# A change to a kernel

A Trainium2 kernel in raw Bass. Each change is traced through the code before it is run; then its result is given, and at the end why.

## The inputs

From the reference program:

~~~python
kernel_name = 'mk_seq_postln_d1_jaxref_r8_7f47a7'
~~~

The reference program's inputs, by name, type and shape:

~~~text
L0_attn_x_BSE: float32 [4, 1024, 128]
L0_attn_w_q: float32 [128, 16, 64]
L0_attn_w_k: float32 [128, 16, 64]
L0_attn_w_v: float32 [128, 16, 64]
L0_attn_w_o: float32 [128, 16, 64]
L0_ffn_W_exp: float32 [128, 512]
L0_ffn_b_exp: float32 [512]
L0_ffn_up_weights: float32 [9, 256, 2, 2]
L0_ffn_up_bias: float32 [512]
L0_ffn_down_weights: float32 [9, 256, 2, 2]
L0_ffn_W_con: float32 [512, 128]
L0_ffn_b_con: float32 [128]
L0_ffn_down_bias: float32 [128]
~~~

## The kernel

This version passes the check below. Parts that the changes do not touch are left out, as marked.

~~~python
from contextlib import ExitStack
import concourse.bass as bass
from concourse import mybir
from concourse.alu_op_type import AluOpType as ALU
ACT = mybir.ActivationFunctionType
F32 = mybir.dt.float32
F32R = mybir.dt.float32r
AX_X = mybir.AxisListType.X
P = 128
B, S, D = 4, 1024, 128
H, K = 16, 64
PAIRS = H // 2
UNITS = B * PAIRS
TILES = S // P
CH = 512
CHUNKS = S // CH
TPC = CH // P
HID = 512
HT = HID // P
STAGES = 9
BLOCK_STAGES = 7
# ... lines 22 to 26 left out
START = [max(0, kt * P - qc * CH) for qc, kt in STEPS]
# ... lines 28 to 33 left out
FIRST_OF = [min(s for s in range(NS) if STEPS[s][0] == qc) for qc in range(CHUNKS)]
# ... lines 35 to 42 left out
assert sorted(s % NS for ss in PV_AFTER.values() for s in ss) == list(range(NS))
# ... lines 44 to 47 left out
MAXES += [("max", ((h, qt, part),)) for qt in range(TPC, TILES) for part in range(2) for h in range(2)
# ... lines 49 to 51 left out
FILL[0] = [[], [], [("proj", 1, 0)]]
FILL[1] = [[], [("proj", 0, 1), ("proj", 1, 1)], [("norm", 1)] + MAXES[0:1]]
# ... lines 54 to 61 left out
FILL[10] = [[("mt",)], [("proj", 0, 0)], []]
# ... lines 63 to 66 left out
FILLERS = [(s, place, f) for s in range(NS) for place in range(3) for f in FILL[s][place]]
EARLY = ("proj", 0, 0)
LAST_PROJ = ("proj", 1, 1)
assert sum(f[0] == "max" for _, _, f in FILLERS) == len(MAXES)
STAGE_UNIT = [1 + 5 * n // 3 for n in range(2 * STAGES + 1)]
COMPOSE = {}
for n in range(2 * STAGES):
    for part in range(3):
        unit = STAGE_UNIT[n] + (part == 2 and STAGE_UNIT[n + 1] > STAGE_UNIT[n] + 1)
        COMPOSE.setdefault((unit, COMPOSE_AFTER[0 if unit > STAGE_UNIT[n] else part]), []).append(3 * n + part)
assert all(len(ops) == 1 for ops in COMPOSE.values()) and max(unit for unit, _ in COMPOSE) < UNITS
# ... lines 78 to 83 stand in the diff
X1_AT = {("x1", g): (UNITS - 1, g + 2 + 4 * (g > 2), 2) for g in range(EARLY_GROUPS)} | {("w2", 0): (UNITS - 1, 11, 2)}
NORMALISE_AT = {t: ((t // TILES + 1) * PAIRS + 3 + t % TILES, 10) for t in range((B - 2) * TILES)}
NORMALISE_AT |= {t: ((B - 1) * PAIRS + 3 + t % TILES // 2, 9 + t % 2) for t in range((B - 2) * TILES, (B - 1) * TILES)}
DEVIATION_AT = {(b + 1) * PAIRS + 2: b for b in range(B - 1)}
OUT_BACK = {0: 1, 1: 2}
def unit_fillers(u):
    b, n = u // PAIRS, u % PAIRS
    rows = []
    for s, place, f in FILLERS:
        if f[0] == "norm":
            missing = u < 1
        elif f == EARLY:
            missing = u + 2 >= UNITS
        elif f[0] == "v":
            missing = u + 1 >= UNITS
        else:
            missing = u + 1 >= UNITS
        if not missing:
            rows.append(LAST_NORM_AT + (f,) if f[0] == "norm" and u == UNITS - 1 else (s, place, f))
# ... lines 103 to 109 stand in the diff
SCHEDULE, NUMBER, n = [], {}, len(PREFETCH)
for u in range(UNITS):
    SCHEDULE.append([])
    for s, place, f in unit_fillers(u):
        SCHEDULE[u].append((s, place, f, n))
        NUMBER[u, f] = n
        n += 1
NUMBER |= {(-1 - (i == len(PREFETCH) - 1) * 0, f): i for i, f in enumerate(PREFETCH[:-1])}
NUMBER |= {(-2, EARLY): 0, (-1, EARLY): len(PREFETCH) - 1}
LAST_NORM, LAST_OUT = n, n + 1
def fillers_at(u, s, place):
    return [(f, n) for at, p, f, n in SCHEDULE[u] if (at, p) == (s, place)]
NSC = 2
assert 2 * NS % NSC == 0 and LAST_PROJ in PREFETCH
def butterfly_op(eng, y, sides, w, stage, rows, part):
# ... lines 125 to 127 left out
    terms = [w[:, :, :, :, i] if rows else w[:, :, :, i, :] for i in range(2)]
# ... lines 129 to 132 left out
    if part == 2:
        return eng.tensor_tensor(pairs, sides[0], sides[1], ALU.add)
    src = pairs[:, :, :, part:part + 1].broadcast_to([y.shape[0], width // 2 // s, s, 2])
    return eng.tensor_tensor(sides[part], src, terms[part], ALU.mult)
def post_norm_layer(nc, x, w_q, w_k, w_v, w_o, W_exp, b_exp, up_w, up_b, down_w, W_con, b_con, down_b, out):
    ctx = ExitStack()
    with ctx:
        def sb(name, shape, dt=F32):
            return ctx.enter_context(nc.sbuf_tensor(name, shape, dt))
        def sem(name):
            return ctx.enter_context(nc.semaphore(name))
        X = sb("X", [P, B * TILES, D])
        XTH = sb("XTH", [P, 2 * S], F32R)
        XTL = sb("XTL", [P, 2 * S], F32R)
        WQKV = sb("WQKV", [P, 3, H * K])
        WOT = sb("WOT", [P, PAIRS, D])
        OT = sb("OT", [P, 3, CHUNKS, CH])
        QH = sb("QH", [P, 2, 2, S], F32R)
        QL = sb("QL", [P, 2, 2, S], F32R)
        KHL = sb("KHL", [P, 2, 2, S], F32R)
        KH1 = sb("KH1", [P, 2, 2, S], F32R)
        PR = sb("PR", [P, PRING, 2, CH])
        SUM = sb("SUM", [P, 3, 2, CH])
# ... lines 156 to 159 left out
        CMASK = sb("CMASK", [P, CH])
        IDN = sb("IDN", [P, P])
        ONES = sb("ONES", [P, K])
        R0 = sb("R0", [P, CH])
        R = sb("R", [P, CHUNKS, CH])
        RCOL = sb("RCOL", [P, 2, 4 * CH // P])
        RROW = nc.dram_tensor("RROW", [2, CHUNKS * CH], F32, kind="Internal").ap()
        MP = sb("MP", [P, 2 * TILES, 2])
        NEGM = sb("NEGM", [P, P])
        NROW = sb("NROW", [2 * TILES, P], F32R)
        MV = sb("MV", [P, B * TILES, 2])
        BS = sb("BS", [P, TPC, 6])
        RSTD = sb("RSTD", [P, B * TILES])
        HALF = sb("HALF", [P, B * TILES])
        W1 = sb("W1", [P, HID])
        SW = sb("SW", [P, 2 * HID])
        W2 = sb("W2", [P, HT, D])
        BC = sb("BC", [P, D])
        BIAS1 = sb("BIAS1", [P, HT])
        ot_flat = OT[:, :, :, :].rearrange("p a q c -> p (a q c)")
# ... lines 180 to 201 stand in the diff
        rows_set, ones_rows_set, bc_made = sem("rows_set"), sem("ones_rows_set"), sem("bc_made")
        idn_set = sem("idn_set")
        pool_passed, dve_passed = sem("pool_passed"), sem("dve_passed")
        pool_self, dve_self = sem("pool_self"), sem("dve_self")
        laid_made, laid_copied, xt_hi = sem("laid_made"), sem("laid_copied"), sem("xt_hi")
        half_set, eps_added = sem("half_set"), sem("eps_added")
        brow_made, rstd_made, w2_made, w2_copied = sem("brow_made"), sem("rstd_made"), sem("w2_made"), sem("w2_copied")
        weights_hi, weights_lo = sem("weights_hi"), sem("weights_lo")
        v_weights_hi, v_weights_lo = sem("v_weights_hi"), sem("v_weights_lo")
        work_ready = sem("work_ready")
        work_free = [sem(f"work_free{i}") for i in range(NWORK)]
        qk_hi = sem("qk_hi")
        dup_landed = [sem("dup_landed0"), sem("dup_landed1")]
        sums_out, sums_landed, recip_made = sem("sums_out"), sem("sums_landed"), sem("recip_made")
        recip_landed, inverse_landed = sem("recip_landed"), sem("inverse_landed")
        negm_made, nrow_made, m_landed = sem("negm_made"), sem("nrow_made"), sem("m_landed")
        scores_ready, exp_done, mask_done = sem("scores_ready"), sem("exp_done"), sem("mask_done")
        pv_done, add_done, o_free = sem("pv_done"), sem("add_done"), sem("o_free")
        h1_added, stats_made = sem("h1_added"), sem("stats_made")
        x1_made, x1t_made, x1t_copied = sem("x1_made"), sem("x1t_made"), sem("x1t_copied")
# ... lines 222 to 232 stand in the diff
        x_tiles = x.rearrange("b (t p) d -> p (b t) d", p=P)
        out_tiles = out.rearrange("b (t p) d -> p (b t) d", p=P)
        def tokens_of(u):
            return u // PAIRS % 2 * S
        def v_units(u):
            return (u + 1, 4, 0) if u % 2 else (u, 2, TPC)
        def values(u, kt):
            return VLO[:, u % 4, kt, :] if kt < TPC else VHI[:, u % 2, kt - TPC, :]
        def keys_of(part, qt):
            lo = part * CH
            return lo, min(CH, (qt + 1) * P - lo)
        def ones_sums(unit, qc):
            return SUM[:, (unit * CHUNKS + qc) % 3, :, :]
        def attended(pair, qc):
            return OT[:, pair % 3, qc, :]
        def prob(unit, s, n=None):
            qc, kt = STEPS[s]
            n = CH - START[s] if n is None else n
            return PR[:, (unit * NS + s) % PRING, :, 0:n]
# ... lines 252 to 266 stand in the diff
            for st in range(STAGES):
                w = up_w[st:st + 1].rearrange("s k i o -> s (k i o)")
                if st < BLOCK_STAGES:
# ... lines 270 to 276 stand in the diff
                for c in range(CHUNKS):
                    cols = slice(c * CH, (c + 1) * CH)
                    sp.wait_ge(qk_hi, (unit * 2 * CHUNKS + (2 * c + 1)))
                    for h, src, dst in ((0, A, Bh), (1, Bh, A)):
                        sp.dma_start(QH[dst, par, h, cols].bitcast(F32), QH[src, par, h, cols].bitcast(F32))\
                            .then_inc(dup_landed[c], 16)
                    sp.wait_ge(qk_hi, (unit * 2 * CHUNKS + (2 * c + 2)))
                    for h, half in ((0, A), (1, Bh)):
                        sp.dma_start(KH1[half, par, h, cols].bitcast(F32), KHL[half, par, h, cols].bitcast(F32))\
                            .then_inc(dup_landed[c], 16)
            def rows(unit):
                par = unit % 2
                sp.wait_ge(nrow_made, (unit + 1))
                for h in range(2):
                    row = K if h == 0 else 0
                    dst = QL[row:row + 1, par, h, :].rearrange("a (t c) -> a t c", t=TILES)
                    sp.dma_start(dst.bitcast(F32), NROW[h * TILES:(h + 1) * TILES, :].bitcast(F32)).then_inc(m_landed, 16)
            def inverses(unit):
                sp.wait_ge(sums_out, unit + 1)
                sp.dma_start(RCOL[:, 0, :], R0[0:P:P // 4, :].rearrange("a (p e) -> a p e", p=P // 4)).then_inc(sums_landed, 16)
                sp.wait_ge(recip_made, unit + 1)
                sp.wait_ge(o_free, unit * CHUNKS + O_CREDIT)
                sp.dma_start(RROW.rearrange("h (p e) -> (h p) e", p=K), RCOL[:, 1, :]).then_inc(recip_landed, 16)
                sp.wait_ge(recip_landed, unit * 16 + 16)
                for h in range(2):
                    sp.dma_start(R[h * K:(h + 1) * K, :, :].rearrange("p q c -> p (q c)"),
# ... lines 303 to 318 stand in the diff
                    rows(u + 1)
                for n in range(2 * STAGES):
                    if STAGE_UNIT[n] - 1 == u:
                        stage_weights(n)
            inverses(UNITS - 1)
            sp.wait_ge(m_landed, 32 * UNITS)
            for c in range(CHUNKS):
                sp.wait_ge(dup_landed[c], 64 * UNITS)
            for g in range(B * CHUNKS):
                sp.wait_ge(out_made, (g + 1) * TPC)
                sp.dma_start(out_tiles[:, g * TPC:(g + 1) * TPC, :],
                             X[:, g * TPC:(g + 1) * TPC, :]).then_inc(out_stored, 16)
            sp.wait_ge(out_stored, 16 * B * CHUNKS)
        @block.gpsimd
        def _(pool):
            nc.gpsimd.memset(IDN[:], 0.0).then_inc(pool_self, 1)
            nc.gpsimd.memset(CMASK[:], 0.0).then_inc(pool_self, 1)
            pool.wait_ge(pool_self, 1)
            nc.gpsimd.affine_select(out=IDN[:], in_=IDN[:], compare_op=ALU.not_equal, fill=1.0, base=0,
                                    pattern=[[-1, P]], channel_multiplier=1).then_inc(idn_set, 1)
            pool.wait_ge(pool_self, 2)
            nc.gpsimd.affine_select(out=CMASK[:, CH - P:], in_=CMASK[:, CH - P:], compare_op=ALU.is_ge, fill=LOWEST,
                                    base=0, pattern=[[-1, P]], channel_multiplier=1).then_inc(consts_set, 1)
            nc.gpsimd.memset(ONES[:], 1.0).then_inc(consts_set, 1)
            nc.gpsimd.memset(HALF[:], -0.5).then_inc(half_set, 1)
            pool.wait_ge(half_set, 1)
            nc.gpsimd.memset(KH1[K:P, :, 0, :].bitcast(F32), 1.0).then_inc(ones_rows_set, 1)
            pool.wait_ge(ones_rows_set, 1)
            nc.gpsimd.memset(KH1[0:K, :, 1, :].bitcast(F32), 1.0).then_inc(ones_rows_set, 1)
            pool.wait_ge(ones_rows_set, 2)
            pool.sem_inc(add_done, ADD_CREDIT)
            pool_n = 2
            pool.wait_ge(in_b, 32)
            pool.wait_ge(in_rows, 16 * STAGES)
            for st in range(STAGES):
                y, scratch, w = (BLOCKS, block_scratch, inner_w[st]) if st < BLOCK_STAGES else \
                    (BROW, row_scratch, outer_w[st - BLOCK_STAGES])
                if st == BLOCK_STAGES:
                    pool.sem_inc(blocks_done, 1)
                    pool.wait_ge(brow_in, 16)
# ... lines 359 to 363 left out
            nc.gpsimd.tensor_tensor(BROW[:, :], BROW[:, :], up_b_row, ALU.add).then_inc(brow_made, 1)
            fill = nc.gpsimd.to_reg(0.0)
            def mask(unit, s):
# ... lines 367 to 369 left out
                pool.sem_inc(pool_passed, 1)
# ... lines 371 to 373 left out
            def add(unit, s):
# ... lines 375 to 382 left out
                if kt > 1:
                    pool.wait_ge(add_done, (unit * (NA) + (adds_until(s) + ADD_CREDIT)))
                    nc.gpsimd.tensor_tensor(total, total, prob(unit, s), ALU.add).then_inc(add_done, 1)
# ... lines 386 to 388 left out
                first = prob(unit, FIRST_OF[qc])
                if START[s]:
                    pool.sem_inc(pool_passed, 1)
                    nc.gpsimd.tensor_copy(ones_sums(unit, qc)[:, :, 0:START[s]], first[:, :, 0:START[s]]).then_inc(add_done, 1)
                nc.gpsimd.tensor_tensor(total, first[:, :, START[s]:], prob(unit, s), ALU.add).then_inc(add_done, 1)
            def compose(n):
                st, part = n // 3, n % 3
# ... lines 396 to 402 stand in the diff
                    pool.wait_ge(composed, n)
                y, stage = (W1[:, :], st) if st < STAGES else (w2t, 2 * STAGES - 1 - st)
                butterfly_op(nc.gpsimd, y, None, SW[:, :], stage, st < STAGES, part).then_inc(composed, 1)
            deviations = [0]
            def deviation(lo, hi):
                rs = RSTD[:, lo:hi]
                nc.gpsimd.tensor_scalar(rs, MV[:, lo:hi, 1], EPS, None, ALU.add).then_inc(eps_added, 1)
                deviations[0] += 1
                pool.wait_ge(eps_added, deviations[0])
                nc.gpsimd.tensor_tensor(rs, rs, HALF[:, 0:hi - lo], ALU.pow).then_inc(rstd_made, 1)
            for u in range(UNITS):
                if u in DEVIATION_AT:
                    b = DEVIATION_AT[u]
                    pool.wait_ge(stats_made, (b + 1) * TILES)
                    deviation(b * TILES, (b + 1) * TILES)
                for s in range(NS):
                    mask(u, s)
                    if s > 0:
                        add(u, s - 1)
                    for n in COMPOSE.get((u, s), []):
                        compose(n)
                add(u, NS - 1)
            pool.wait_ge(stats_made, B * TILES)
            deviation((B - 1) * TILES, B * TILES)
            for g in range(B * CHUNKS):
                pool.wait_ge(x1_made, (g + 1) * TPC)
                pool.wait_ge(stats_made, (B * CHUNKS + g + 1) * TPC)
                deviation(g * TPC, (g + 1) * TPC)
# ... lines 431 to 450 stand in the diff
                lay(n)
            def take_work(at):
                if at >= NWORK:
                    pe.wait_ge(work_free[at % NWORK], at // NWORK)
                return WORK[at % NWORK]
            def evacuated(at):
                pe.wait_ge(work_free[at % NWORK], (at // NWORK + 1))
            def filler(u, f, at):
                w = take_work(at)
                if f[0] == "proj":
# ... lines 461 to 464 left out
                    cols = slice(tokens_of(unit) + c * CH, tokens_of(unit) + (c + 1) * CH)
                    nc.tensor.matmul(w[:, :], WST[:, 0, n, :], XTH[:, cols], start=True, stop=False)
                    nc.tensor.matmul(w[:, :], WST[:, 1, n, :], XTH[:, cols], start=False, stop=False)
                    t = nc.tensor.matmul(w[:, :], WST[:, 0, n, :], XTL[:, cols], start=False, stop=True)
                elif f[0] == "v":
# ... lines 470 to 472 left out
                    for i in range(2):
                        lo = tokens_of(unit) + (tile + 2 * f[1] + i) * P
                        out = w[:, i * 2 * P:(i + 1) * 2 * P]
                        nc.tensor.matmul(out, XTH[:, lo:lo + P], WSV[:, 0, :], start=True, stop=False)
                        nc.tensor.matmul(out, XTH[:, lo:lo + P], WSV[:, 1, :], start=False, stop=False)
                        t = nc.tensor.matmul(out, XTL[:, lo:lo + P], WSV[:, 0, :], start=False, stop=True)
                elif f[0] == "max":
                    pieces = f[1]
                    unit, nxt = u + 1, (u + 1) % 2
                    for c in range(CHUNKS):
                        if f == MAXES[c * CHUNK0_MAXES]:
                            evacuated(NUMBER[u - (c == 0), ("proj", 0, c)])
                            evacuated(NUMBER[u, ("proj", 1, c)])
                            pe.wait_ge(dup_landed[c], (unit + 1) * 64)
                    at_col = 0
                    for h, qt, part in pieces:
                        lo, n = keys_of(part, qt)
                        t = nc.tensor.matmul(w[:, at_col:at_col + n], QH[:, nxt, h, qt * P:(qt + 1) * P],
                                             KHL[:, nxt, h, lo:lo + n], start=True, stop=True)
                        at_col += n
                elif f[0] == "mt":
# ... lines 494 to 499 stand in the diff
                    _, qc, last = f
                    pe.wait_ge(o_free, last * CHUNKS + qc + 1 + O_CREDIT)
                    for k in range(TPC):
                        for pair in (last - 1, last):
                            t = nc.tensor.matmul(w[:, k * P:(k + 1) * P], attended(pair, qc)[:, k * P:(k + 1) * P],
                                                 WOT[:, pair % PAIRS, :], start=pair < last, stop=pair == last)
                elif f[0] == "x1":
# ... lines 507 to 512 stand in the diff
                        t = nc.tensor.transpose(w[:, i * P:(i + 1) * P], w2t[:, i * P:(i + 1) * P], IDN[:])
                else:
                    norm(w, u - 1)
                    return
                t.then_inc(work_ready, 1)
            def norm(w, unit):
                pe.wait_ge(add_done, (unit + 1) * NA + ADD_CREDIT)
                M = P // 4
                for h in range(2):
                    for qc in range(CHUNKS):
                        at_row = (h * CHUNKS + qc) * M
                        t = nc.tensor.matmul(w[at_row:at_row + M, :], ONES[:, 0:M], ones_sums(unit, qc)[:, h, :],
                                             start=True, stop=True)
                t.then_inc(work_ready, 1)
            def scores(unit, s):
                qc, kt = STEPS[s]
                par = unit % 2
                q0, n = qc * CH + START[s], CH - START[s]
                for h in range(2):
                    use = 2 * s + h
                    dst = SC[use % NSC][:, 0:n]
# ... lines 534 to 542 left out
            def fill(u, s, place):
                for f, n in fillers_at(u, s, place):
                    filler(u, f, n)
            def pv(unit, s):
                qc, kt = STEPS[s]
                n = CH - START[s]
# ... lines 549 to 555 left out
                for h in range(2):
                    t = nc.tensor.matmul(O[qc][h * K:(h + 1) * K, START[s]:], values(unit, kt)[:, h * K:(h + 1) * K],
                                         p[:, h, :], start=kt == 0, stop=s == LAST_OF[qc])
                t.then_inc(pv_done, 1)
            def window(u):
                for s in range(NS):
                    scores(u, s)
                    fill(u, s, BEHIND)
                    for ps in PV_AFTER.get(s, []):
                        if ps >= 0:
                            pv(u, ps)
# ... lines 567 to 586 stand in the diff
                pv(UNITS - 1, s)
            norm(take_work(LAST_NORM), UNITS - 1)
            pe.wait_ge(exp_done, UNITS * 2 * NS + EXP_CREDIT)
            def transpose_x1(g):
                for i in range(TPC):
                    pe.wait_ge(x1_made, g * TPC + i + 1)
                    t = nc.tensor.transpose(O[g % 2][:, i * P:(i + 1) * P], X[:, g * TPC + i, :], IDN[:])
                t.then_inc(x1t_made, 1)
            def up(g):
                pe.wait_ge(x1t_copied, g + 1)
                for t_ in range(HT):
                    if g == 0 and t_ >= 2:
                        evacuated(LAST_NORM - 3 + t_)
                    if g > 0:
                        pe.wait_ge(gelu_done, (g - 1) * HT + t_ + 1)
                    nc.tensor.matmul(hid_banks[t_], W1[:, t_ * P:(t_ + 1) * P], x1T[g % EARLY_GROUPS], start=True,
                                     stop=True).then_inc(hid_ready, 1)
            def down(g):
                pe.wait_ge(gelu_done, (g + 1) * HT)
                if g < 2:
                    evacuated(LAST_OUT + g)
                    evacuated(NUMBER[UNITS - 1, ("w2", 0)])
                else:
                    pe.wait_ge(h2_made, g - 1)
                for i in range(TPC):
                    for t_ in range(HT):
                        t = nc.tensor.matmul(y_banks[g % 2][:, i * P:(i + 1) * P], G[g % (DOWN_LAG + 1)][:, t_, i * P:(i + 1) * P],
                                             W2[:, t_, :], start=t_ == 0, stop=t_ == HT - 1)
# ... lines 615 to 619 left out
            for g in range(DOWN_LAG, B * CHUNKS):
                up(g)
                down(g - DOWN_LAG)
                if EARLY_GROUPS <= g + 2 < B * CHUNKS:
                    transpose_x1(g + 2)
            for g in range(B * CHUNKS - DOWN_LAG, B * CHUNKS):
                down(g)
        @block.scalar
        def _(act):
            def hi(dst, src):
                return nc.scalar.activation(dst, src, ACT.Copy)
            def stage_weights(unit):
                col = unit % PAIRS * P
                hi(WST[:, 0, :, :], WQKV[:, 0:2, col:col + P]).then_inc(weights_hi, 1)
            def stage_v_weights(unit):
                col = unit % PAIRS * P
                hi(WSV[:, 0, :], WQKV[:, 2, col:col + 2 * P]).then_inc(v_weights_hi, 1)
# ... lines 637 to 651 stand in the diff
                    _, n, c = f
                    nxt = (u + 1 + (f == EARLY)) % 2
                    cols = slice(c * CH, (c + 1) * CH)
                    T = QH if n == 0 else KHL
                    hi(T[0:K, nxt, 0, cols], w[0:K, :])
                    hi(T[K:P, nxt, 1, cols], w[K:P, :]).then_inc(qk_hi, 1)
                elif f[0] == "v":
# ... lines 659 to 663 left out
                    hi(dst, w[:, :].rearrange("p (t u k) -> p t u k", t=2, u=2)).then_inc(free, 1)
                elif f[0] == "lay":
                    lo = f[1] % 2 * S + f[2] * 2 * P
                    hi(XTH[:, lo:lo + 2 * P], w[:, 0:2 * P]).then_inc(xt_hi, 1)
                else:
# ... lines 669 to 671 left out
                    act.sem_inc(free, 1)
            def exp(unit, s, h):
                qc, kt = STEPS[s]
                n, use = CH - START[s], 2 * s + h
                act.wait_ge(scores_ready, (unit * (2 * NS) + (use + 1)))
                if h == 0:
                    before, back = (s - PRING, 0) if s >= PRING else (s - PRING + NS, -NA)
                    act.wait_ge(pv_done, (unit * (NS) + (s + 1 - PRING + PV_CREDIT)))
                    act.wait_ge(add_done, (unit * (NA) + (adds_reading(before) + back + ADD_CREDIT)))
                nc.scalar.activation(prob(unit, s)[:, h, :], SC[use % NSC][:, 0:n], ACT.Exp,
# ... lines 682 to 696 stand in the diff
                    exp(u, s, 0)
                    for place in range(3):
                        for f, n in fillers_at(u, s, place):
                            evacuate(u, f, n)
                            if f != LAST_PROJ or u + 2 < UNITS:
                                staged(u, f)
                        if place == BETWEEN:
                            exp(u, s, 1)
            evacuate(UNITS, ("norm", 1), LAST_NORM)
            for g in range(B * CHUNKS):
                for t_ in range(HT):
                    act.wait_ge(hid_ready, g * HT + t_ + 1)
                    if t_ == 0 and g > DOWN_LAG:
                        act.wait_ge(y_ready, g - DOWN_LAG)
                    nc.scalar.activation(G[g % (DOWN_LAG + 1)][:, t_, :], hid_banks[t_], ACT.Gelu,
                                         bias=BIAS1[:, t_:t_ + 1]).then_inc(gelu_done, 1)
        @block.vector
        def _(dve):
            links = [0]
            def link(op):
                links[0] += 1
                op.then_inc(dve_self, 1)
                dve.wait_ge(dve_self, links[0])
            def lo(dst, src, hi_part):
                return nc.vector.tensor_tensor(dst, src, hi_part.bitcast(F32), ALU.subtract)
            nc.vector.memset(QL[K:P, :, 0, :].bitcast(F32), 0.0)
            nc.vector.memset(QL[0:K, :, 1, :].bitcast(F32), 0.0)
# ... lines 724 to 745 stand in the diff
                lo(WST[:, 1, :, :], WQKV[:, 0:2, col:col + P], WST[:, 0, :, :]).then_inc(weights_lo, 1)
            def stage_v_low(unit):
                col = unit % PAIRS * P
# ... lines 749 to 755 stand in the diff
                w = WORK[at % NWORK]
                free = work_free[at % NWORK]
                if f[0] == "proj":
                    _, n, c = f
                    unit = u + 1 + (f == EARLY)
                    nxt = unit % 2
                    done = {(0, 0): 1, (1, 0): 2, (0, 1): 3, (1, 1): 4}[(n, c)]
                    dve.wait_ge(qk_hi, unit * 4 + done)
                    cols = slice(c * CH, (c + 1) * CH)
                    A, Bh = slice(0, K), slice(K, P)
                    if n == 0:
                        lo(QL[A, nxt, 0, cols], w[A, :], QH[A, nxt, 0, cols])
                        op = lo(QL[Bh, nxt, 1, cols], w[Bh, :], QH[Bh, nxt, 1, cols])
                    else:
                        lo(KHL[Bh, nxt, 0, cols], w[A, :], KHL[A, nxt, 0, cols])
                        op = lo(KHL[A, nxt, 1, cols], w[Bh, :], KHL[Bh, nxt, 1, cols])
                    op.then_inc(free, 1)
                elif f[0] == "max":
                    pieces = f[1]
                    dve.wait_ge(work_ready, at + 1)
                    at_col = 0
                    for h, qt, part in pieces:
                        _, n = keys_of(part, qt)
                        cell = MP[:, h * TILES + qt, part:part + 1]
                        cols = w[:, at_col:at_col + n]
                        at_col += n
                        if (part + 1) * TPC > qt:
                            op = nc.vector.tensor_tensor_reduce(cols, cols, CMASK[:, CH - n:], 1.0, LOWEST,
                                                                ALU.add, ALU.max, cell)
                        else:
                            op = nc.vector.tensor_reduce(cell, cols, AX_X, ALU.max)
                    op.then_inc(free, 1)
                    if f == MAXES[-1]:
                        dve.wait_ge(free, at // NWORK + 1)
                        nc.vector.tensor_reduce(NEGM[:, 0:2 * TILES], MP[:, :, :], AX_X, ALU.max,
                                                negate=True).then_inc(negm_made, 1)
                elif f[0] == "mt":
                    dve.wait_ge(work_ready, at + 1)
                    if u >= 0:
                        dve.wait_ge(m_landed, (u + 1) * 32)
                    nc.vector.tensor_copy(NROW[:, :], w[0:2 * TILES, 0:P]).then_inc(nrow_made, 1)
# ... lines 797 to 803 stand in the diff
                    _, qc, last = f
                    first = last // PAIRS * TILES + qc * TPC
                    dve.wait_ge(work_ready, at + 1)
                    xs = X[:, first:first + TPC, :]
                    nc.vector.tensor_tensor(xs, w[:, :].rearrange("p (t d) -> p t d", t=TPC), xs, ALU.add).then_inc(free, 1)
                    if last % PAIRS < PAIRS - 1:
                        return
                    dve.wait_ge(free, at // NWORK + 1)
                    for t in range(first, first + TPC):
                        nc.vector.bn_stats(BS[:, t - first, :], X[:, t, :]).then_inc(h1_added, 1)
                    dve.wait_ge(h1_added, first + TPC)
                    for t in range(first, first + TPC):
                        nc.vector.bn_aggr(MV[:, t, :], BS[:, t - first, :]).then_inc(stats_made, 1)
                elif f[0] == "x1":
                    g = f[1]
                    dve.wait_ge(work_ready, at + 1)
                    nc.vector.tensor_copy(x1T[g], w[:, :]).then_inc(x1t_copied, 1)
# ... lines 821 to 826 stand in the diff
            def add_bc(g):
                xs = X[:, g * TPC:(g + 1) * TPC, :]
                bc = BC[:, :].rearrange("p (a d) -> p a d", a=1).broadcast_to([P, TPC, D])
                link(nc.vector.tensor_tensor(xs, xs, bc, ALU.add))
            def normalise_tile(t, done):
                nc.vector.tensor_scalar(X[:, t, :], X[:, t, :], MV[:, t, 0:1], RSTD[:, t:t + 1],
                                        ALU.subtract, ALU.mult).then_inc(done, 1)
# ... lines 834 to 839 left out
            def scale(unit):
                dve.wait_ge(inverse_landed, unit * 32 + 32)
                for qc in range(CHUNKS):
                    nc.vector.tensor_tensor(attended(unit, qc), O[qc][:, :], R[:, qc, :], ALU.mult).then_inc(o_free, 1)
            def window(u):
                for s in range(NS):
                    for at, _, f, n in SCHEDULE[u]:
                        if at != s:
# ... lines 848 to 856 left out
                    if s == (SCALE_AFTER if u < UNITS - 1 else LAST_SCALE) and u > 0:
                        scale(u - 1)
                    for t, when in NORMALISE_AT.items():
                        if when == (u, s):
                            dve.wait_ge(rstd_made, t // TILES + 1)
                            normalise_tile(t, x1_made)
            dve.wait_ge(consts_set, 1)
# ... lines 864 to 877 stand in the diff
                nc.vector.tensor_copy(x1T[g % EARLY_GROUPS], O[g % 2][:, :]).then_inc(x1t_copied, 1)
                add_bc(g)
            dve.wait_ge(bc_made, 1)
            for u in range(UNITS):
                window(u)
            recip(UNITS - 1)
            scale(UNITS - 1)
            for qc in range(CHUNKS):
                consume(UNITS + qc, ("out", qc, UNITS - 1), LAST_OUT + qc)
            def residual(g):
                dve.wait_ge(y_ready, g + 1)
                xs = X[:, g * TPC:(g + 1) * TPC, :]
                nc.vector.tensor_tensor(xs, y_banks[g % 2][:, :].rearrange("p (t d) -> p t d", t=TPC), xs,
                                        ALU.add).then_inc(h2_made, 1)
                dve.wait_ge(h2_made, g + 1)
                for i in range(TPC):
                    nc.vector.bn_stats(BS[:, i, :], X[:, g * TPC + i, :]).then_inc(h1_added, 1)
                dve.wait_ge(h1_added, (B * CHUNKS + g + 1) * TPC)
                for i in range(TPC):
                    nc.vector.bn_aggr(MV[:, g * TPC + i, :], BS[:, i, :]).then_inc(stats_made, 1)
            def result(g):
                dve.wait_ge(rstd_made, B + g + 1)
                normalise(g, out_made)
            dve.wait_ge(rstd_made, B)
            for g in range(EARLY_GROUPS, B * CHUNKS):
                normalise(g, x1_made)
            for g in range(B * CHUNKS):
# ... lines 905 to 907 left out
                if g + EARLY_GROUPS < B * CHUNKS:
                    copy_x1t(g + EARLY_GROUPS)
            result(B * CHUNKS - 1)
# ... lines 911 to 913 left out
_OUTS = [((B, S, D), "float32")]
def kernel(**inputs):
# ... lines 916 to 925 left out
    for i, (shape, dtype) in enumerate(_OUTS):
# ... lines 927 to 932 left out
~~~

## The check

Each version is built for the chip and then run in the instruction-level simulator with its race detector on. The run must end, and the outputs must be finite and agree with the reference within bounds. A version can fail by a data race, a semaphore race, a deadlock, NaN or inf, wrong values, a read of memory that it has not written, or a refusal by the build. The simulator fills memory that was never written with NaN and refuses most reads of bytes that still belong to an earlier tile.

## Change 1, to the kernel above

~~~diff
--- before.py
+++ after.py
@@ -78,6 +78,7 @@
 NWORK = 4
 LAY_UNITS = TILES // 2
 LAY_AT = (8, 2)
+ONCE_AT = {("wo", 0): (3, 2), ("wo", 1): (6, 2), ("bias", 0): (9, 2), ("con", 0): (10, 2)}
 EARLY_GROUPS = 2 * (B - 1)
 LAST_NORM_AT = (1, 1)
 LAST_SCALE = 4
@@ -103,7 +104,9 @@
     if u >= 2:
         rows.append(OUT_AT[u % 2] + (("out", u % 2, u - OUT_BACK[u % 2]),))
     rows += [(s, place, f) for f, (unit, s, place) in X1_AT.items() if unit == u]
-    if 0 < b < B - 1 and n < LAY_UNITS:
+    if u == 0:
+        rows += [(s, place, f) for f, (s, place) in ONCE_AT.items()]
+    if b < B - 1 and n < LAY_UNITS:
         rows.append(LAY_AT + (("lay", b + 1, n),))
     return sorted(rows, key=lambda row: row[:2])
 PREFETCH = [("proj", 0, 0), ("v", 0), ("proj", 1, 0), ("proj", 0, 1), ("v", 1), ("proj", 1, 1)] + MAXES + [("mt",), ("proj", 0, 0)]
@@ -180,22 +183,23 @@
         inner_w = [ot_flat[0:HT, st * 2 * P:(st + 1) * 2 * P] for st in range(BLOCK_STAGES)]
         BLOCKS = R[0:HT, 0, 0:P]
         w_raw = PR[:, :, :, :].rearrange("p a h c -> p (a h c)")
-        wo_nat = w_raw[:, 0:1024]
-        wcon_nat = w_raw[:, 1024:1536].rearrange("p (t d) -> p t d", t=HT)
-        up_b_row = w_raw[0:1, 2048:2048 + HID]
-        outer_w = [w_raw[0:1, 3072 + i * S:3072 + (i + 1) * S] for i in range(STAGES - BLOCK_STAGES)]
+        wo_nat = ot_flat[:, BLOCK_STAGES * 2 * P:BLOCK_STAGES * 2 * P + PAIRS * P]
+        wcon_nat = R[:, 1, :].rearrange("p (t d) -> p t d", t=HT)
         fly = SUM[:, :, :, :].rearrange("p a h c -> p (a h c)")
         block_scratch, row_scratch = fly[0:HT, 0:2 * P], fly[0:1, 0:2 * HID]
-        down_row = w_raw[:, 2560:2560 + D]
+        outer_w = [fly[0:1, (1 + i) * 2 * CH:(2 + i) * 2 * CH] for i in range(STAGES - BLOCK_STAGES)]
+        down_row = SW[:, 0:D]
         BROW = R0[0:1, :]
         w2t = W2[:, :, :].rearrange("p t d -> p (t d)")
+        up_b_row = w2t[0:1, :]
         x1T = [WQKV[:, g // 2, g % 2 * CH:(g % 2 + 1) * CH] for g in range(EARLY_GROUPS)]
         G = [w_raw[:, i * HT * CH:(i + 1) * HT * CH].rearrange("p (t c) -> p t c", t=HT) for i in range(DOWN_LAG + 1)]
         SC = [ctx.enter_context(nc.psum_tensor(f"SC{i}", [P, CH], F32)) for i in range(NSC)]
         O = [ctx.enter_context(nc.psum_tensor(f"O{i}", [P, CH], F32)) for i in range(2)]
         WORK = [ctx.enter_context(nc.psum_tensor(f"WORK{i}", [P, CH], F32)) for i in range(NWORK)]
-        in_x, in_w = [sem("in_x0"), sem("in_x1")], sem("in_w")
+        in_x, in_w, in_first = [sem(f"in_x{i}") for i in range(B + 1)], sem("in_w"), sem("in_first")
         in_exp, in_wo, in_con, in_b, in_bc = sem("in_exp"), sem("in_wo"), sem("in_con"), sem("in_b"), sem("in_bc")
+        con_copied = sem("con_copied")
         in_rows, blocks_done, brow_in = sem("in_rows"), sem("blocks_done"), sem("brow_in")
         stage_in, composed = sem("stage_in"), sem("composed")
         consts_set = sem("consts_set")
@@ -222,11 +226,7 @@
         hid_ready, gelu_done, y_ready, h2_made = sem("hid_ready"), sem("gelu_done"), sem("y_ready"), sem("h2_made")
         out_made, out_stored = sem("out_made"), sem("out_stored")
         EXP_CREDIT, PV_CREDIT, ADD_CREDIT, O_CREDIT = NSC, PRING, PRING + 2, 2
-        LAY = [("x", g) for g in range(2 * CHUNKS)] + [("wo", g) for g in range(CHUNKS)] + [("con", 0)]
-        def lays_after(n):
-            return [CHUNKS + (n - 8) // 2] if n >= 8 and n % 2 == 0 and CHUNKS + (n - 8) // 2 < len(LAY) else []
-        assert CHUNKS + (len(PREFETCH) - 9) // 2 >= len(LAY)
-        lay_banks = [SC[0][:, :], SC[1][:, :], O[0][:, :], O[1][:, :]]
+        lay_banks = [SC[0][:, :], SC[1][:, :]]
         hid_banks = [SC[0][:, :], SC[1][:, :], WORK[(LAST_NORM - 1) % NWORK][:, :],
                      WORK[LAST_NORM % NWORK][:, :]]
         y_banks = [WORK[LAST_OUT % NWORK], WORK[(LAST_OUT + 1) % NWORK]]
@@ -252,15 +252,19 @@
         block = ctx.enter_context(nc.Block())
         @block.sync
         def _(sp):
-            sp.dma_start(X[:, 0:TILES, :], x_tiles[:, 0:TILES, :]).then_inc(in_x[0], 16)
-            for n, w in enumerate((w_q, w_k, w_v)):
-                sp.dma_start(WQKV[:, n, :], w.rearrange("e h k -> e (h k)")).then_inc(in_w, 16)
+            sp.dma_start(X[:, 0:TPC, :], x_tiles[:, 0:TPC, :]).then_inc(in_x[0], 16)
+            weights = [w.rearrange("e h k -> e (h k)") for w in (w_q, w_k, w_v)]
+            first = [P, P, 2 * P]
+            for n, w in enumerate(weights):
+                sp.dma_start(WQKV[:, n, 0:first[n]], w[:, 0:first[n]]).then_inc(in_first, 16)
+            sp.dma_start(X[:, TPC:TILES, :], x_tiles[:, TPC:TILES, :]).then_inc(in_x[1], 16)
             sp.dma_start(BLOCKS, b_exp.rearrange("(a n) -> a n", a=HT)).then_inc(in_b, 16)
             sp.dma_start(up_b_row, up_b.rearrange("(a n) -> a n", a=1)).then_inc(in_b, 16)
-            sp.dma_start(W1[:, :], W_exp).then_inc(in_exp, 16)
             def stage_weights(n):
                 if n > 0:
                     sp.wait_ge(composed, 3 * n)
+                else:
+                    sp.wait_ge(bc_made, 1)
                 w, st = (up_w, n) if n < STAGES else (down_w, 2 * STAGES - 1 - n)
                 src = w[st:st + 1].rearrange("a k i o -> a (k i o)").broadcast_to([P, 2 * HID])
                 sp.dma_start(SW[:, :], src).then_inc(stage_in, 16)
@@ -270,7 +274,8 @@
                     sp.dma_start(inner_w[st], w.rearrange("s (a n) -> (s a) n", a=HT)).then_inc(in_rows, 16)
                 else:
                     sp.dma_start(outer_w[st - BLOCK_STAGES], w).then_inc(in_rows, 16)
-            sp.dma_start(X[:, TILES:, :], x_tiles[:, TILES:, :]).then_inc(in_x[1], 16)
+            for n, w in enumerate(weights):
+                sp.dma_start(WQKV[:, n, first[n]:], w[:, first[n]:]).then_inc(in_w, 16)
             def copies(unit):
                 par = unit % 2
                 A, Bh = slice(0, K), slice(K, P)
@@ -303,16 +308,21 @@
                                  RROW[h:h + 1, :].broadcast_to([K, CHUNKS * CH])).then_inc(inverse_landed, 16)
             copies(0)
             sp.sem_inc(sums_landed, 16)
-            sp.wait_ge(blocks_done, 1)
-            sp.dma_start(BROW, BLOCKS).then_inc(brow_in, 16)
             sp.dma_start(wo_nat, w_o.rearrange("e h k -> e (h k)")).then_inc(in_wo, 16)
             sp.dma_start(wcon_nat, W_con.rearrange("(t p) d -> p t d", p=P)).then_inc(in_con, 16)
             sp.dma_start(BC[:, :], b_con.rearrange("(a n) -> a n", a=1).broadcast_to([P, D])).then_inc(in_bc, 16)
             sp.dma_start(down_row, down_b.rearrange("(a n) -> a n", a=1).broadcast_to([P, D])).then_inc(in_bc, 16)
+            sp.wait_ge(blocks_done, 1)
+            sp.dma_start(BROW, BLOCKS).then_inc(brow_in, 16)
+            sp.dma_start(W1[:, :], W_exp).then_inc(in_exp, 16)
+            sp.dma_start(X[:, TILES:2 * TILES, :], x_tiles[:, TILES:2 * TILES, :]).then_inc(in_x[2], 16)
             rows(0)
             for u in range(UNITS):
                 if u + 1 < UNITS:
                     copies(u + 1)
+                if u < 2:
+                    sp.dma_start(X[:, (u + 2) * TILES:(u + 3) * TILES, :],
+                                 x_tiles[:, (u + 2) * TILES:(u + 3) * TILES, :]).then_inc(in_x[u + 3], 16)
                 if u > 0:
                     inverses(u - 1)
                 if u + 1 < UNITS:
@@ -396,7 +406,7 @@
                 if n == 0:
                     pool.wait_ge(in_exp, 16)
                 if n == 3 * STAGES:
-                    pool.wait_ge(laid_copied, len(LAY))
+                    pool.wait_ge(con_copied, 1)
                 if part == 0:
                     pool.wait_ge(stage_in, 16 * (st + 1))
                 if n > 0 and part != 1:
@@ -431,20 +441,9 @@
         @block.tensor
         def _(pe):
             def lay(n):
-                what, g = LAY[n]
-                if what == "x":
-                    pe.wait_ge(in_x[g >= CHUNKS], 16)
-                    tiles = [X[:, g * TPC + i, :] for i in range(TPC)]
-                elif what == "wo":
-                    pe.wait_ge(in_wo, 16)
-                    tiles = [wo_nat[:, (g * TPC + i) * P:(g * TPC + i + 1) * P] for i in range(TPC)]
-                else:
-                    pe.wait_ge(in_con, 16)
-                    tiles = [wcon_nat[:, i, :] for i in range(HT)]
-                if n >= 4:
-                    pe.wait_ge(laid_copied, n - 3)
-                for i, tile in enumerate(tiles):
-                    t = nc.tensor.transpose(lay_banks[n % 4][:, i * P:(i + 1) * P], tile, IDN[:])
+                pe.wait_ge(in_x[n], 16)
+                for i in range(TPC):
+                    t = nc.tensor.transpose(lay_banks[n][:, i * P:(i + 1) * P], X[:, n * TPC + i, :], IDN[:])
                 t.then_inc(laid_made, 1)
             pe.wait_ge(idn_set, 1)
             for n in range(CHUNKS):
@@ -494,6 +493,7 @@
                     pe.wait_ge(negm_made, u + 2)
                     t = nc.tensor.transpose(w[:, 0:P], NEGM[:, :], IDN[:])
                 elif f[0] == "lay":
+                    pe.wait_ge(in_x[f[1] + 1], 16)
                     for i in range(2):
                         t = nc.tensor.transpose(w[:, i * P:(i + 1) * P], X[:, f[1] * TILES + 2 * f[2] + i, :], IDN[:])
                 elif f[0] == "out":
@@ -507,6 +507,19 @@
                     pe.wait_ge(x1_made, (f[1] + 1) * TPC)
                     for i in range(TPC):
                         t = nc.tensor.transpose(w[:, i * P:(i + 1) * P], X[:, f[1] * TPC + i, :], IDN[:])
+                elif f[0] == "wo":
+                    pe.wait_ge(in_wo, 16)
+                    for i in range(TPC):
+                        pr = f[1] * TPC + i
+                        t = nc.tensor.transpose(w[:, i * P:(i + 1) * P], wo_nat[:, pr * P:(pr + 1) * P], IDN[:])
+                elif f[0] == "con":
+                    pe.wait_ge(in_con, 16)
+                    for i in range(HT):
+                        t = nc.tensor.transpose(w[:, i * P:(i + 1) * P], wcon_nat[:, i, :], IDN[:])
+                elif f[0] == "bias":
+                    pe.wait_ge(brow_made, 1)
+                    for i in range(HT):
+                        t = nc.tensor.matmul(w[:, i:i + 1], BROW[:, i * P:(i + 1) * P], ONES[0:1, 0:1], start=True, stop=True)
                 elif f[0] == "w2":
                     pe.wait_ge(composed, 6 * STAGES)
                     for i in range(HT):
@@ -567,20 +580,13 @@
                         elif u > 0:
                             pv(u - 1, NS + ps)
                     fill(u, s, LATE)
-            pe.wait_ge(laid_copied, CHUNKS)
+            pe.wait_ge(consts_set, 2)
+            pe.wait_ge(ones_rows_set, 2)
             for n, f in enumerate(PREFETCH):
+                for c in range(CHUNKS):
+                    if f in (("proj", 0, c), ("v", c)):
+                        pe.wait_ge(laid_copied, c + 1)
                 filler(-2 if n == 0 else -1, f, n)
-                for job in lays_after(n):
-                    lay(job)
-            pe.wait_ge(consts_set, 2)
-            pe.wait_ge(brow_made, 1)
-            pe.wait_ge(laid_copied, len(LAY) - 3)
-            for i in range(HT):
-                t = nc.tensor.matmul(lay_banks[len(LAY) % 4][:, i:i + 1], BROW[:, i * P:(i + 1) * P], ONES[0:1, 0:1],
-                                     start=True, stop=True)
-            t.then_inc(laid_made, 1)
-            pe.wait_ge(ones_rows_set, 2)
-            pe.wait_ge(laid_copied, len(LAY) + 1)
             for u in range(UNITS):
                 window(u)
             for s in PV_LEFT:
@@ -637,15 +643,15 @@
             nc.scalar.preload_act_table_set("natural_log_exp_and_others")
             def lay(n):
                 act.wait_ge(laid_made, n + 1)
-                hi(XTH[:, n * CH:(n + 1) * CH], lay_banks[n % 4]).then_inc(xt_hi, 1)
-            for n in range(CHUNKS):
-                lay(n)
-            act.wait_ge(in_w, 48)
+                hi(XTH[:, n * CH:(n + 1) * CH], lay_banks[n]).then_inc(xt_hi, 1)
+            act.wait_ge(in_first, 48)
             stage_weights(0)
+            lay(0)
             stage_v_weights(0)
+            lay(1)
             def evacuate(u, f, at):
                 w, free = WORK[at % NWORK], work_free[at % NWORK]
-                if f[0] in ("max", "mt", "out", "x1", "w2"):
+                if f[0] in ("max", "mt", "out", "x1", "w2", "wo", "con", "bias"):
                     return
                 act.wait_ge(work_ready, at + 1)
                 if f[0] == "proj":
@@ -682,15 +688,14 @@
                                      scale=K ** -0.5).then_inc(exp_done, 1)
             def staged(u, f):
                 if f == LAST_PROJ:
+                    if u < 0:
+                        act.wait_ge(in_w, 48)
                     stage_weights(u + 2)
                 if f == ("v", 1) and u % 2 == 0 and u + 2 < UNITS:
                     stage_v_weights(u + 2)
             act.wait_ge(rows_set, 1)
             for n, f in enumerate(PREFETCH):
                 evacuate(-2 if n == 0 else -1, f, n)
-                for job in lays_after(n):
-                    if LAY[job][0] == "x":
-                        lay(job)
                 staged(-1, f)
             for u in range(UNITS):
                 for s in range(NS):
@@ -724,22 +729,8 @@
             nc.vector.memset(NEGM[:], 0.0)
             nc.vector.memset(MP[:], LOWEST).then_inc(rows_set, 1)
             def lay(n):
-                what, g = LAY[n]
-                bank = lay_banks[n % 4]
-                if what == "x":
-                    dve.wait_ge(xt_hi, n + 1)
-                    op = lo(XTL[:, g * CH:(g + 1) * CH], bank, XTH[:, g * CH:(g + 1) * CH])
-                else:
-                    dve.wait_ge(laid_made, n + 1)
-                    if what == "wo":
-                        op = nc.vector.tensor_copy(WOT[:, g * TPC:(g + 1) * TPC, :],
-                                                   bank.rearrange("p (t d) -> p t d", t=TPC))
-                    else:
-                        op = nc.vector.tensor_copy(w2t, bank)
-                op.then_inc(laid_copied, 1)
-            for n in range(CHUNKS):
-                lay(n)
-            dve.wait_ge(in_w, 48)
+                dve.wait_ge(xt_hi, n + 1)
+                lo(XTL[:, n * CH:(n + 1) * CH], lay_banks[n], XTH[:, n * CH:(n + 1) * CH]).then_inc(laid_copied, 1)
             def stage_low(unit):
                 col = unit % PAIRS * P
                 dve.wait_ge(weights_hi, unit + 1)
@@ -749,7 +740,9 @@
                 dve.wait_ge(v_weights_hi, unit // 2 + 1)
                 lo(WSV[:, 1, :], WQKV[:, 2, col:col + 2 * P], WSV[:, 0, :]).then_inc(v_weights_lo, 1)
             stage_low(0)
+            lay(0)
             stage_v_low(0)
+            lay(1)
             for cr, n in ((exp_done, EXP_CREDIT), (pv_done, PV_CREDIT), (o_free, O_CREDIT)):
                 dve.sem_inc(cr, n)
             def consume(u, f, at):
@@ -797,7 +790,7 @@
                     dve.wait_ge(nrow_made, u + 2)
                     dve.sem_inc(free, 1)
                 elif f[0] == "lay":
-                    dve.wait_ge(xt_hi, 2 * CHUNKS + (f[1] - 2) * LAY_UNITS + f[2] + 1)
+                    dve.wait_ge(xt_hi, CHUNKS + (f[1] - 1) * LAY_UNITS + f[2] + 1)
                     at_tok = f[1] % 2 * S + f[2] * 2 * P
                     lo(XTL[:, at_tok:at_tok + 2 * P], w[:, 0:2 * P], XTH[:, at_tok:at_tok + 2 * P]).then_inc(free, 1)
                 elif f[0] == "out":
@@ -821,6 +814,20 @@
                     dve.wait_ge(x1t_copied, g + 1)
                     dve.sem_inc(free, 1)
                     add_bc(g)
+                elif f[0] == "wo":
+                    dve.wait_ge(work_ready, at + 1)
+                    nc.vector.tensor_copy(WOT[:, f[1] * TPC:(f[1] + 1) * TPC, :],
+                                          w[:, :].rearrange("p (t d) -> p t d", t=TPC)).then_inc(free, 1)
+                elif f[0] == "con":
+                    dve.wait_ge(work_ready, at + 1)
+                    nc.vector.tensor_copy(w2t, w[:, :]).then_inc(con_copied, 1)
+                    dve.wait_ge(con_copied, 1)
+                    dve.sem_inc(free, 1)
+                elif f[0] == "bias":
+                    dve.wait_ge(in_bc, 32)
+                    nc.vector.tensor_tensor(BC[:, :], BC[:, :], down_row, ALU.add).then_inc(bc_made, 1)
+                    dve.wait_ge(work_ready, at + 1)
+                    nc.vector.tensor_copy(BIAS1[:, :], w[:, 0:HT]).then_inc(free, 1)
                 elif f[0] == "w2":
                     dve.wait_ge(work_ready, at + 1)
                     nc.vector.tensor_copy(w2t, w[:, :]).then_inc(free, 1)
@@ -864,14 +871,8 @@
             for n, f in enumerate(PREFETCH):
                 if f[0] != "v":
                     consume(-2 if n == 0 else -1, f, n)
-                for job in lays_after(n):
-                    lay(job)
                 if f == LAST_PROJ:
                     stage_low(1)
-            dve.wait_ge(in_bc, 32)
-            nc.vector.tensor_tensor(BC[:, :], BC[:, :], down_row, ALU.add).then_inc(bc_made, 1)
-            dve.wait_ge(laid_made, len(LAY) + 1)
-            nc.vector.tensor_copy(BIAS1[:, :], lay_banks[len(LAY) % 4][:, 0:HT]).then_inc(laid_copied, 1)
             def copy_x1t(g):
                 dve.wait_ge(x1t_made, g - EARLY_GROUPS + 1)
                 dve.wait_ge(hid_ready, (g - EARLY_GROUPS + 1) * HT)
~~~

### Trace

1. Hunks in order.
- Schedule constants: `ONCE_AT` adds fillers wo0, wo1, bias, con at steps 3, 6, 9, 10, place 2.
- `unit_fillers`: these run at `u == 0`; `lay` now runs for b = 0 too.
- Staging views: `wo_nat` moves to OT, `wcon_nat` to R[:,1], `outer_w` to SUM, `down_row` to SW, `up_b_row` to W2. Semaphores: five `in_x`, `in_first`, `con_copied`.
- `LAY`/`lays_after` removed; `lay_banks` is SC0, SC1.
- sp: X in chunks, WQKV in two parts, `stage_weights(0)` waits on `bc_made`, BROW and W1 loads moved later, later X loads in the unit loop.
- pool: compose n = 27 waits on `con_copied`.
- PE: `lay` simplified; fillers lay, wo, con, bias; prologue jobs removed.
- act: prologue order, new skip list, `in_w` wait in `staged`.
- DVE: `lay` simplified; `consume` branches for wo, con, bias; the `xt_hi` count changes; the prologue block that made `bc_made` and BIAS1 is removed.

2. Staging overlap. OT holds 3*2*512 = 3072 columns per partition. `inner_w` uses 7*256 = 1792 (0 to 1791); `wo_nat` is 1792 to 2815. These are disjoint and in range. SUM holds 3072: `row_scratch` 0 to 1023, `outer_w` 1024 to 2047 and 2048 to 3071. Disjoint. BLOCKS is in R[:,0] and `wcon_nat` in R[:,1]. No overlap.

3. Does `up_b_row` in W2 get overwritten by con too soon? Pool reads it and then raises `brow_made`. PE bias waits `pe.wait_ge(brow_made, 1)`, DVE bias waits on `work_ready`, and con is consumed on DVE after bias. That chain orders the read before the `w2t` copy.

4. Does SW conflict? `down_row` is SW[:,0:128], loaded by sp. `stage_weights(0)` overwrites SW only after `sp.wait_ge(bc_made, 1)`, and `bc_made` follows the add that reads `down_row`. The data order is right, provided `bc_made` is reached.

5. WQKV parts. `first = [P, P, 2 * P]` covers `stage_weights(0)` (columns 0 to 127) and `stage_v_weights(0)` (0 to 255 of V). Act waits `in_first` at 48, all three DMAs in full. `staged(-1, LAST_PROJ)` waits `in_w` at 48 before `stage_weights(1)` reads columns 128 to 255. The later V read is at u = 0, behind the same act wait. DVE reads come behind `weights_hi` and `v_weights_hi`. Closed.

6. Prologue lays. PE lays 0 and 1 into SC0 and SC1 after `in_x[0]` and `in_x[1]`. Act raises `xt_hi` to 1 and 2; DVE waits n + 1 and raises `laid_copied` to 1 and 2. PE waits `laid_copied` c + 1 at ("proj",0,c) or ("v",c). PREFETCH starts with proj(0,0), v0, proj(1,0), proj(0,1): chunk 1 is waited for before its first use. Scores on SC follow both. Window lays: f[1] = 1, f[2] = 0 gives `xt_hi` 2 + 0 + 0 + 1 = 3, the third increment; the last, f[1] = 3, f[2] = 3, gives 2 + 8 + 3 + 1 = 14 = 2 + 12. Counts agree.

7. Slot numbering. Unit 0 gains four once-fillers, and b = 0 gains `LAY_UNITS` = 4 lays. LAST_NORM moves by 8, which is 0 mod `NWORK` = 4, so `hid_banks` and `y_banks` stay on the same banks. PSUM stays at 2 + 2 + 4 = 8 banks. Each new filler frees its slot once: wo and bias by `then_inc(free, 1)`, con by `sem_inc(free, 1)`.

8. Removed block and its waits. The old DVE prologue had `tensor_tensor(BC, BC, down_row).then_inc(bc_made, 1)` after the PREFETCH loop. The sole printed increment of `bc_made` now sits in `consume` under `f[0] == "bias"`. Who waits on it? sp in `stage_weights(0)`, and what else? After `copy_x1t` stand the unchanged lines:
`dve.wait_ge(bc_made, 1)`
`for u in range(UNITS):`
`    window(u)`.
The diff's last hunk ends inside `copy_x1t`, above them, so this wait stays.

9. Can the wait be met? The bias filler is not in PREFETCH (proj, v, MAXES, mt, proj). It enters through `if u == 0:` in `unit_fillers`, at (9, 2), so its `consume` is issued inside `window(0)` on DVE. DVE stands at `bc_made >= 1` before `window(0)`, with `bc_made` at 0. The increment comes later in DVE's own stream, and a wait holds everything behind it. No other printed engine line increments `bc_made`; the credit loop covers `exp_done`, `pv_done` and `o_free` only. The left-out DVE lines 848 to 856 belong to `window` itself, and so also lie behind the wait.

10. Spread of the stall. PE and act enter window 0, and PE soon needs `work_free` from DVE's consumption of unit 0 fillers through `take_work`. sp stops at `rows(1)`, `nrow_made` at least 2, which DVE raises in `window(0)`. pool stops on `composed`/`stage_in` or `exp_done`. Nothing frees DVE. The run cannot end.

11. Does something fail sooner? `wo_nat`, `wcon_nat`, BC and `down_row` are loaded into bytes with no earlier user. The BROW load waits for `blocks_done`, as printed. X loads 16 to 31 write tiles nobody has touched. Steps 2 to 6 show no race in the prologue, and no new operand is illegal: the bias matmul takes BROW and ONES on partition 0 as before, and the copies read PSUM from DVE.

12. Weighing. The self-wait of DVE on `bc_made` before `window(0)` holds on every schedule and comes right after the prologue. No earlier fault is found. The forecast is a deadlock, with every engine waiting behind DVE.

Verdict before the run: it deadlocks (chance of passing: 2 in 100).

### Result

The version deadlocked.

~~~text
DeadlockException: Deadlock detected!
simulate(): machine quiescent with 5 timeline(s) still parked — deadlock:
  Core 0: DVE waits for an instruction of its own.
  Core 0: DVE is stuck at I-13320 (EventSemaphore, just before kernel.py:726): bc_made (Sem121) is 0 and must be >= 1. DVE I-13387 (TensorTensor, kernel.py:828) would add 1, but comes 53 instructions after this wait, on the same engine.
  Core 0: PL is stuck at I-951 (EventSemaphore, just before kernel.py:382): exp_done (Sem157) is 6 and must be >= 8. ACT I-10134 (Activation, kernel.py:687) would add 1, but comes 1 instruction after I-10133, where ACT is stuck; 763 more instructions would add to it.
  Core 0: SP is stuck at I-109 (DMACopy, kernel.py:298): nrow_made (Sem154) is 1 and must be >= 2. DVE I-13392 (TensorCopy, kernel.py:789) would add 1, but comes 56 instructions after I-13320, where DVE is stuck; 30 more instructions would add to it.
  Core 0: ACT is stuck at I-10133 (EventSemaphore, just before kernel.py:687): scores_ready (Sem156) is 4 and must be >= 5. PE I-3038 (Matmult, kernel.py:552) would add 1, but comes 4 instructions after I-3033, where PE is stuck; 763 more instructions would add to it.
  Core 0: PE is stuck at I-3033 (EventSemaphore, just before kernel.py:489): work_free1 (Sem142) is 7 and must be >= 8. DVE I-13322 (TensorTensor, kernel.py:726) would add 1, but comes 2 instructions after I-13320, where DVE is stuck; 238 more instructions would add to it.
~~~

## Why change 1 failed

Another version passed the same check. Against the failing version:

~~~diff
--- before.py
+++ after.py
@@ -828,6 +828,7 @@
                     nc.vector.tensor_tensor(BC[:, :], BC[:, :], down_row, ALU.add).then_inc(bc_made, 1)
                     dve.wait_ge(work_ready, at + 1)
                     nc.vector.tensor_copy(BIAS1[:, :], w[:, 0:HT]).then_inc(free, 1)
+                    dve.wait_ge(bc_made, 1)
                 elif f[0] == "w2":
                     dve.wait_ge(work_ready, at + 1)
                     nc.vector.tensor_copy(w2t, w[:, :]).then_inc(free, 1)
@@ -878,7 +879,6 @@
                 dve.wait_ge(hid_ready, (g - EARLY_GROUPS + 1) * HT)
                 nc.vector.tensor_copy(x1T[g % EARLY_GROUPS], O[g % 2][:, :]).then_inc(x1t_copied, 1)
                 add_bc(g)
-            dve.wait_ge(bc_made, 1)
             for u in range(UNITS):
                 window(u)
             recip(UNITS - 1)
~~~

DVE waits for its own later instruction. The change deleted the prologue add `nc.vector.tensor_tensor(BC[:, :], BC[:, :], down_row, ALU.add).then_inc(bc_made, 1)` and put it in the `f[0] == "bias"` branch of `consume`. That filler comes from `ONCE_AT` only at `u == 0`, so DVE issues it inside `window(0)`. The unchanged `dve.wait_ge(bc_made, 1)` still stood before `for u in range(UNITS):`. The message gives `bc_made` 0 at I-13320, with the increment at I-13387, 53 instructions later on the same engine.

The rest follows. PE lacks `work_free1` 8, which DVE I-13322 would supply; ACT lacks a score from PE, PL an exp from ACT, and SP `nrow_made` 2 from DVE. In the passing kernel the add preceded the wait.

The repair deletes the early wait and places it after the bias add in `consume`. That is a cure: the increment now precedes the wait, which still stands ahead of the later `add_bc` reads of BC. Keeping one is the sure form, since the Trainium skill's VectorE page says the drain alone does not make a same-engine read-after-write safe, though it measured that one intervening VectorE op also removes the stale read.

The rule comes from the message and the code's order. A chip would be harmed too (not run): the skill's debugging page names unsatisfiable semaphore waits as a cause of kernel hangs.

The trace in hindsight. The forecast was right, by the right cause. Step 9 decided it, after step 8 noticed the surviving wait: the only printed increment of `bc_made` lies behind DVE's own wait. Step 10 names the wrong call for PE's stall. The message has `work_free1` at 7 of 8, and the missing increment is DVE's first work in `window(0)`, the `("proj", 1, 0)` filler, so that filler is number 29. The norm filler is missing at `u == 0`, so `MAXES[0]` is number 32 and its `take_work` asks only for `work_free0`; the wait that holds is `evacuated(NUMBER[u, ("proj", 1, c)])`. The verdict does not rest on it. Recounted: OT columns 1792 to 2815, `xt_hi` 3 and 14, and the shift of `LAST_NORM` by 8 all hold. Step 10 left pool open between `composed`/`stage_in` and `exp_done`; the message settles it as `exp_done`, 6 against 8. Its SP stall matches the message, and so does PE's dependence on DVE for a `work_free`. The later pass of the repaired version, in the simulator, leaves no fault in the relocated staging buffers that step 2 and steps 3 to 5 examined.

To carry over. When a semaphore's only increment moves from an engine's prologue into its scheduled loop, find every wait on it in that same engine's stream and check that each still comes after the increment.
